# A change to a kernel

A Trainium2 kernel in Tile for eight cores. Each change is traced through the code before it is run; then its result is given, and at the end why.

## The inputs

From the reference program:

~~~python
kernel_name = 'mk_flamingo_gated_d1_seqx_r2_b7317b'
~~~

The reference program's inputs, by name, type and shape, before any split over the cores:

~~~text
x: bfloat16 [16, 224, 512]
ctx_1024: bfloat16 [16, 750, 512]
ctxb_2048x32: bfloat16 [16, 750, 32]
g_xattn: bfloat16 [1]
g_ffn: bfloat16 [1]
L0_xattn_Wq: bfloat16 [512, 512]
L0_xattn_bq: bfloat16 [512]
L0_xattn_Wk: bfloat16 [512, 512]
L0_xattn_bk: bfloat16 [512]
L0_xattn_Wv: bfloat16 [512, 512]
L0_xattn_bv: bfloat16 [512]
L0_xattn_Wo: bfloat16 [512, 512]
L0_xattn_bo: bfloat16 [512]
L0_ffn_router_w: bfloat16 [512, 16]
L0_ffn_wg_r: bfloat16 [16, 512, 128]
L0_ffn_wu_r: bfloat16 [16, 512, 128]
L0_ffn_wd_r: bfloat16 [16, 128, 512]
L0_ffn_wg_s: bfloat16 [2, 512, 256]
L0_ffn_wu_s: bfloat16 [2, 512, 256]
L0_ffn_wd_s: bfloat16 [2, 256, 512]
~~~

## The kernel

This version passes the check below. Parts that the changes do not touch are left out, as marked.

~~~python
import concourse.bass as bass
import concourse.tile as tile
from concourse import mybir
from concourse.masks import make_identity
F32 = mybir.dt.float32
F16 = mybir.dt.float16
BF16 = mybir.dt.bfloat16
I32 = mybir.dt.int32
U32 = mybir.dt.uint32
ALU = mybir.AluOpType
ACT = mybir.ActivationFunctionType
AX = mybir.AxisListType
# ... lines 13 to 24 left out
def rstd_newton(nc, pool, var, rstd, shape, tag):
# ... lines 26 to 31 left out
    nc.vector.tensor_scalar(y[:].bitcast(I32), yi[:], -1.0, float(0x5F3759DF), op0=ALU.mult, op1=ALU.add)
    cur = y[:]
    for it in range(2):
        nc.vector.scalar_tensor_tensor(a[:], in0=cur, scalar=-0.5, in1=cur, op0=ALU.mult, op1=ALU.mult)
        nc.vector.tensor_tensor(a[:], a[:], v[:], op=ALU.mult)
        dst = rstd if it == 1 else y[:]
        nc.vector.scalar_tensor_tensor(dst, in0=a[:], scalar=1.5, in1=cur, op0=ALU.add, op1=ALU.mult)
# ... lines 39 to 43 left out
NT = NE + NV
NS = NT * TS
NC = NS // 128
NG = (NT + 3) // 4
def kernel(tc, ins, outs):
# ... lines 49 to 53 left out
    with es:
        cp = es.enter_context(tc.sbuf_pool(name="const", bufs=1))
        wk = es.enter_context(tc.sbuf_pool(name="work", bufs=2))
        es2 = ExitStack()
        ap_ = es2.enter_context(tc.sbuf_pool(name="attn", bufs=1))
        dp = es.enter_context(tc.tile_pool(name="dram", bufs=1, space=bass.MemoryType.DRAM))
        pp = es.enter_context(tc.psum_pool(name="psA", bufs=1))
        x_sb = ap_.tile([112, 4, 512], BF16, name="x_sb")
        en_sb = ap_.tile([KP, 12, 32], BF16, name="en_sb")
        bt = cp.tile([12, 128], BF16, name="bt")
        bo_bc = ap_.tile([112, 512], BF16, name="bo_bc")
        g_sb = cp.tile([128, 2], BF16, name="g_sb")
# ... lines 66 to 68 left out
        wo = cp.tile([128, 4, 512], BF16, name="wo")
        rw = cp.tile([128, 4, 16], BF16, name="rw")
        wgs = cp.tile([128, 2, 4, 256], BF16, name="wgs")
        wus = cp.tile([128, 2, 4, 256], BF16, name="wus")
        wds = cp.tile([128, 4, 512], BF16, name="wds")
        wgr = cp.tile([128, 16, 4, 128], BF16, name="wgr")
        wur = cp.tile([128, 16, 4, 128], BF16, name="wur")
        wdr = cp.tile([128, 16, 512], BF16, name="wdr")
# ... lines 77 to 112 left out
        wz = cp.tile([128, 128], BF16, name="wz")
        nc.vector.memset(wz[:], 0.0)
        idf = cp.tile([128, 128], F32, name="idf")
        make_identity(nc, idf[:])
        idb = cp.tile([128, 128], BF16, name="idb")
        idh = cp.tile([128, 128], F16, name="idh")
        ones_b = cp.tile([128, 32], BF16, name="ones_b")
        nc.vector.memset(ones_b[:], 1.0)
        ones_f = cp.tile([2, 128], F32, name="ones_f")
        nc.vector.memset(ones_f[:], 1.0)
        hm = cp.tile([128, 4], BF16, name="hm")
# ... lines 124 to 126 left out
        hmf = cp.tile([128, 4], F32, name="hmf")
        nc.vector.tensor_copy(hmf[:], hm[:])
        io_ri = cp.tile([112, 112], I32, name="io_ri")
        nc.gpsimd.iota(io_ri[:], pattern=[[1, 112]], base=0, channel_multiplier=0)
        io_ci = cp.tile([112, 1], I32, name="io_ci")
        nc.gpsimd.iota(io_ci[:], pattern=[[0, 1]], base=0, channel_multiplier=1)
        io_r = cp.tile([112, 112], F32, name="io_r")
        io_c = cp.tile([112, 1], F32, name="io_c")
        tri = cp.tile([112, 112], BF16, name="tri")
        onesm = cp.tile([112, 112], BF16, name="onesm")
        u64 = cp.tile([16, 16], BF16, name="u64")
        u1 = cp.tile([16, 16], BF16, name="u1")
        def route_consts():
# ... lines 140 to 143 left out
            nc.vector.tensor_scalar(u64[:], io_r[0:16, 0:16], io_c[0:16], float(TS), op0=ALU.is_gt, op1=ALU.mult)
            nc.vector.tensor_scalar(u1[:], io_r[0:16, 0:16], io_c[0:16], None, op0=ALU.is_ge)
        tg = cp.tile([128, 2], F32, name="tg")
        xnT = ap_.tile([128, 4, 448], F16, name="xnT")
        qT = ap_.tile([128, 4, 448], F16, name="qT")
        kT = ap_.tile([128, 4, 2, 6, 128], F16, name="kT")
        v_sb = ap_.tile([KP, 12, 512], BF16, name="v_sb")
        oT = cp.tile([128, 4, 448], F16, name="oT")
        gate_bc = ap_.tile([128, 2, 750], F16, name="gate_bc")
        bs = ap_.tile([112, 512], F32, name="bs")
        xb = cp.tile([112, 4, 512], F32, name="xb")
        x2 = xb
        xn2T = cp.tile([128, 4, 448], F16, name="xn2T")
        bcol = cp.tile([128, 12], F32, name="bcol")
        flag_i = cp.tile([1, 1], I32, name="flag_i")
        xs_d = [dp.tile([NS, 512], F16, name=f"xs_d{b}") for b in range(1)]
        y_d = [dp.tile([NS, 512], BF16, name=f"y_d{b}") for b in range(1)]
        posu = [cp.tile([112, 4], U32, name=f"posu{b}") for b in range(1)]
        expi = [cp.tile([1, NV], I32, name=f"expi{b}") for b in range(1)]
        w2s = cp.tile([112, 2, 2], F32, name="w2s")
        combT_d = dp.tile([16, 224], F16, name="combT_d")
        comb1 = [None]
        zt = ap_.tile([128, 512], F16, name="zt")
        nc.gpsimd.memset(zt[:], 0.0)
        mx = cp.tile([128, 12], F32, name="mx")
# ... lines 169 to 171 left out
        def mmt(shape, dt, name):
            return pp.tile(shape, dt, name=name, tag="mm", bufs=2)
        def sct():
            return pp.tile([128, 2, 512], F32, name="sc", tag="sc", bufs=3)
        def scv(shape, dt, name):
            return pp.tile(shape, dt, name=name, tag="sc", bufs=3)
        gh = wk.tile([KP, 12], F32, name="gh", bufs=1)
# ... lines 179 to 185 left out
        def gate1t(em):
            emt = mmt([1, KP], F32, "emt")
            nc.tensor.transpose(emt[:], em[:], idf[0:KP, 0:KP])
            return emt
        def gate2(b, es_, emt):
# ... lines 191 to 194 left out
            emb = mmt([KP, 1], F32, "emb")
            nc.tensor.matmul(emb[:], lhsT=ones_f[0:1, 0:KP], rhs=em1[:], start=True, stop=True)
            gt = wk.tile([KP, 6], F32, name="gt")
            nc.vector.tensor_scalar(gt[:], es_[:], emb[:], 0.1, op0=ALU.mult, op1=ALU.is_gt)
            nc.vector.tensor_scalar(gh[:, b * 6 : b * 6 + 6], gt[:], 0.9, 0.1, op0=ALU.mult, op1=ALU.add)
            gw = ap_.tile([KP, 6, 128], F16, name="gw", tag="gw")
            nc.gpsimd.tensor_copy(gw[:], gh[:, b * 6 : b * 6 + 6].unsqueeze(2).to_broadcast([KP, 6, 128]))
            return gw
        def gate3(b, gw):
            for c in range(2):
                gp = mmt([128, 3, KP], F32, "gp")
# ... lines 206 to 208 left out
        def ln1a(b):
            mv = wk.tile([112, 2, 2], F32, name="mv", bufs=1)
# ... lines 211 to 215 left out
        def ln1b(b, mv):
            rs = wk.tile([112, 2, 1], F32, name="rs", bufs=1)
            rstd_newton(nc, wk, mv[:, :, 1:2], rs[:], [112, 2, 1], "1")
            xns = []
            for i in range(2):
                xn = wk.tile([112, 512], F16, name="xn")
                nc.vector.tensor_scalar(xn[:], x_sb[:, 2 * b + i, :], mv[:, i, 0:1], rs[:, i, :], op0=ALU.subtract, op1=ALU.mult)
                xns.append(xn)
            return xns
        def ln1_t(b, xns):
            for i in range(2):
                t = 2 * b + i
                tp = mmt([128, 4, 112], F16, "tp")
                for k in range(4):
                    nc.tensor.transpose(tp[:, k, :], xns[i][:].rearrange("p (a k) -> p k a", k=4)[:, k, :], idh[0:112, 0:112])
                nc.scalar.activation(xnT[:, :, t * 112 : t * 112 + 112], tp[:], ACT.Copy)
        def qproj(b):
            for d2 in range(2):
                qp = mmt([128, 2, 224], F32, "qp")
# ... lines 235 to 242 left out
        def ctx_transpose(b, kts):
            if b not in ctxT:
                ctxT[b] = ap_.tile([128, 4, 750], BF16, name="ctxT", tag="ctxT")
            for kt in kts:
                tp = mmt([128, 4, 128], BF16, "tpc")
# ... lines 248 to 254 left out
        def kproj(b, d):
            for c in range(2):
                kp = mmt([128, 3, KP], F32, "kp")
# ... lines 258 to 262 left out
                nc.vector.scalar_tensor_tensor(
                    kT[:, d, b, 3 * c : 3 * c + 3, 0:KP], in0=kp[:], scalar=bcol[:, 4 + d : 5 + d],
                    in1=gate_bc[:, b, c * 375 : c * 375 + 375].rearrange("p (a c) -> p a c", a=3), op0=ALU.add, op1=ALU.mult,
                )
            ksq_(b, d)
        def vproj(b, kts):
            for kt in kts:
                vp = mmt([KP, 512], F32, "vp")
# ... lines 271 to 277 left out
        def scores(b, d, half):
            units = [(0, 0), (0, 1), (1, 0)] if half == 0 else [(1, 1), (2, 0), (2, 1)]
            scs = [sct() for _ in units]
            def mm(u, kk, hh):
                kp_, hp = units[u]
                h, kt = hp * 2 + hh, kp_ * 2 + kk
                nc.tensor.matmul(
                    scs[u][:, hh, kk * 224 : kk * 224 + 224],
                    lhsT=kT[32 * h : 32 * h + 32, d, b, kt, :], rhs=qT[32 * h : 32 * h + 32, d, b * 224 : b * 224 + 224],
                    start=True, stop=True,
                )
            for kk in range(2):
                for u in range(2):
                    for hh in range(2):
                        mm(u, kk, hh)
            for kk in range(2):
                for hh in range(2):
                    mm(2, kk, hh)
            for u, (kp_, hp) in enumerate(units):
                p = ap_.tile([128, 2, 448], BF16, name="p", tag="p", bufs=PB)
                nc.scalar.activation(p[:], scs[u][:, :, 0:448], ACT.Exp, scale=SCALE)
                pt[(b, d, kp_, hp)] = p
            hp = half
            if (b, d) == (1, 3):
                return
            ps = ap_.tile([128, 2, 448], BF16, name="ps", tag="ps", bufs=4)
            nc.gpsimd.tensor_tensor(ps[:], pt[(b, d, 0, hp)][:], pt[(b, d, 1, hp)][:], op=ALU.add)
            pt[(b, d, hp)] = ps
        def pv(b, d):
            acc = mmt([128, 2, 224], F32, "acc")
            r = wk.tile([128, 224], F32, name="r")
            last = (b, d) == (1, 3)
            def den(first):
                pieces = []
                for kk in range(2):
                    for src in range(3) if last else (2, 3):
                        pieces.append((src, kk))
                for n, (src, kk) in enumerate(pieces):
                    for h in range(4):
                        p = pt[(b, d, h // 2)] if src == 3 else pt[(b, d, src, h // 2)]
                        nc.tensor.matmul(
                            acc[32 * h : 32 * h + 32, 1, :], lhsT=ones_b[0:KP, :], rhs=p[0:KP, h % 2, kk * 224 : kk * 224 + 224],
                            start=(first and n == 0), stop=(n == len(pieces) - 1), skip_group_check=True, tile_position=(0, 32 * h),
                        )
                nc.scalar.activation(r[:], acc[:, 1, :], ACT.Ln)
                nc.scalar.activation(r[:], r[:], ACT.Exp, scale=-1.0)
            if last:
                den(True)
            for kt in range(6):
                for h in range(4):
                    p = pt[(b, d, kt // 2, h // 2)]
                    nc.tensor.matmul(
                        acc[32 * h : 32 * h + 32, 0, :], lhsT=v_sb[:, b * 6 + kt, d * 128 + h * 32 : d * 128 + h * 32 + 32],
                        rhs=p[0:KP, h % 2, (kt % 2) * 224 : (kt % 2) * 224 + 224],
                        start=(kt == 0 and not last), stop=(kt == 5), skip_group_check=True, tile_position=(0, 32 * h),
                    )
            if not last:
                den(False)
            nc.vector.tensor_tensor(oT[:, d, b * 224 : b * 224 + 224], acc[:, 0, :], r[:], op=ALU.mult)
        def norms_sq(b):
            qs = ap_.tile([128, 4, 224], BF16, name="qsq")
            nc.gpsimd.tensor_tensor(qs[:], qT[:, :, b * 224 : b * 224 + 224], qT[:, :, b * 224 : b * 224 + 224], op=ALU.mult)
            return qs
        ksqs = {}
        def ksq_(b, d):
            ks = ap_.tile([128, 6, 128], BF16, name="ksq", bufs=3)
            nc.gpsimd.tensor_tensor(ks[:], kT[:, d, b], kT[:, d, b], op=ALU.mult)
            ksqs[(b, d)] = ks
        def norms(b, ds, qs=None):
            nk = mmt([128, 20, 4], F32, "nk")
# ... lines 348 to 356 left out
        def bound():
            m1 = wk.tile([128, 2], F32, name="m1", bufs=1)
            nc.vector.tensor_reduce(m1[:, 0:1], mx[:, 0:2], axis=AX.X, op=ALU.max)
            nc.vector.tensor_reduce(m1[:, 1:2], mx[:, 4:8], axis=AX.X, op=ALU.max)
            mxt = mmt([1, 2, 128], F32, "mxt")
            for j in range(2):
                nc.tensor.matmul(mxt[:, j, :], lhsT=m1[:, j : j + 1], rhs=idf[:], start=True, stop=True)
            m2 = wk.tile([1, 2], F32, name="m2", bufs=1)
            nc.vector.tensor_reduce(m2[:], mxt[:], axis=AX.X, op=ALU.max)
            m3 = wk.tile([1, 1], F32, name="m3", bufs=1)
            nc.vector.tensor_tensor(m3[:], m2[:, 0:1], m2[:, 1:2], op=ALU.mult)
            nc.vector.tensor_scalar(m3[:], m3[:], SAFE2, None, op0=ALU.is_le)
            nc.vector.tensor_scalar(flag_i[:], m3[:], -1.0, 1.0, op0=ALU.mult, op1=ALU.add)
        bvw = ap_.tile([128, 4, 112], BF16, name="bvw")
        def bias_pre():
            for d in range(4):
                nc.gpsimd.tensor_copy(bvw[:, d, :], bcol[:, 8 + d : 9 + d].to_broadcast([128, 112]))
        def bias_out():
            bp = mmt([112, 512], F32, "bp")
            for d in range(4):
                nc.tensor.matmul(bp[:], lhsT=bvw[:, d, :], rhs=wo[:, d, :], start=(d == 0), stop=(d == 3))
            nc.vector.tensor_tensor(bs[:], bp[:], bo_bc[:], op=ALU.add)
            nc.vector.tensor_scalar(bs[:], bs[:], tg[0:112, 0:1], None, op0=ALU.mult)
        def set_xb(ts):
            for t in ts:
                nc.gpsimd.tensor_tensor(xb[:, t, :], x_sb[:, t, :], bs[:], op=ALU.add)
        def oproj(b, mv2, psf):
            for i in range(2):
                t = b * 2 + i
                op2 = psf([112, 512], F32, "op2")
                for d in range(4):
                    nc.tensor.matmul(op2[:], lhsT=oT[:, d, t * 112 : t * 112 + 112], rhs=wo[:, d, :], start=(d == 0), stop=(d == 3))
                nc.vector.scalar_tensor_tensor(x2[:, t, :], in0=op2[:], scalar=tg[0:112, 0:1], in1=xb[:, t, :], op0=ALU.mult, op1=ALU.add)
# ... lines 390 to 407 stand in the diff
                tp = psf([128, 4, 112], F16, "tp2")
                for k in range(4):
                    nc.tensor.transpose(tp[:, k, :], xns[i][:].rearrange("p (a k) -> p k a", k=4)[:, k, :], idh[0:112, 0:112])
                if act:
                    nc.scalar.activation(xn2T[:, :, t * 112 : t * 112 + 112], tp[:], ACT.Copy)
                else:
                    nc.vector.tensor_copy(xn2T[:, :, t * 112 : t * 112 + 112], tp[:])
        def router(b, psf):
            lp = psf([112, 2, 16], F32, "lp")
            for i in range(2):
                t = b * 2 + i
                for k in range(4):
                    nc.tensor.matmul(lp[:, i, :], lhsT=xn2T[:, k, t * 112 : t * 112 + 112], rhs=rw[:, k, :], start=(k == 0), stop=(k == 3))
            lg = wk.tile([112, 2, 16], F32, name="lg")
            nc.vector.tensor_copy(lg[:], lp[:])
            t8 = wk.tile([112, 2, 8], F32, name="t8")
            i8 = wk.tile([112, 2, 8], U32, name="i8")
            nm2 = wk.tile([112, 2, 1], F32, name="nm2")
# ... lines 426 to 431 left out
            nc.vector.tensor_scalar(nm2[:], t8[:, :, 0:1], -1.0, None, op0=ALU.mult)
# ... lines 433 to 437 left out
            nc.vector.scalar_tensor_tensor(sm[:], in0=zz[:], scalar=1e-9, in1=sm[:], op0=ALU.mult, op1=ALU.add)
# ... lines 439 to 441 left out
            if b == 1:
                w2 = wk.tile([112, 2, 2], F32, name="w2")
                nc.vector.tensor_tensor(w2[:], e2[:], sm[:].unsqueeze(2).to_broadcast([112, 2, 2]), op=ALU.mult)
                comb = wk.tile([112, 2, 16], F32, name="comb")
                c2 = wk.tile([112, 2, 16], F32, name="c2")
                for i in range(2):
                    nc.vector.tensor_scalar(comb[:, i, :], io_r[:, 0:16], fi[:, i, 0:1], w2[:, i, 0:1], op0=ALU.is_equal, op1=ALU.mult)
                    nc.vector.tensor_scalar(c2[:, i, :], io_r[:, 0:16], fi[:, i, 1:2], w2[:, i, 1:2], op0=ALU.is_equal, op1=ALU.mult)
                nc.vector.tensor_tensor(comb[:], comb[:], c2[:], op=ALU.add)
                return comb
            nc.vector.scalar_tensor_tensor(
                w2s[:], in0=e2[:], scalar=tg[0:112, 1:2], in1=sm[:].unsqueeze(2).to_broadcast([112, 2, 2]), op0=ALU.mult, op1=ALU.mult
# ... lines 454 to 462 left out
        def route2(b, m, psf):
            ct = psf([16, 112], F32, "ct")
            for i in range(2):
                nc.tensor.matmul(ct[:], lhsT=m[:, i, :], rhs=onesm[:], start=(i == 0), stop=(i == 1))
            ti = wk.tile([16, 112], I32, name="ti")
            nc.vector.tensor_scalar(ti[:], ct[:], float(TS - 1), None, op0=ALU.add)
            nc.vector.tensor_scalar(ti[:], ti[:], TSH, None, op0=ALU.logical_shift_right)
            tT = wk.tile([16, 112], BF16, name="tT")
            nc.vector.tensor_scalar(tT[:], ti[:], -1.0, 0.0, op0=ALU.add, op1=ALU.max)
            return tT
        def route3(b, oh, m, fi, tT, xns, psf):
            pr = psf([112, 4, 16], F32, "pr")
# ... lines 475 to 480 left out
            for k in range(2):
                nc.vector.tensor_tensor(tmp[:, 0, :, k, :], oh[:, :, k, :], pr[:, 0:2, :], op=ALU.mult)
            nc.vector.tensor_tensor(
                tmp[:, 1].rearrange("p i k e -> p (i k) e"), oh[:].rearrange("p i k e -> p (i k) e"), pr[:, 2, :].unsqueeze(1).to_broadcast([112, 4, 16]), op=ALU.mult
# ... lines 485 to 490 left out
            nc.vector.scalar_tensor_tensor(d_[:], in0=fi[:].rearrange("p i k -> p (i k)"), scalar=float(TS), in1=q_, op0=ALU.mult, op1=ALU.subtract)
            nc.vector.scalar_tensor_tensor(d_[:], in0=r_, scalar=float(TS), in1=d_[:], op0=ALU.is_lt, op1=ALU.mult)
# ... lines 493 to 495 left out
            for i in range(2):
                for k in range(2):
                    j = 2 * i + k
                    r = nc.gpsimd.indirect_dma_start(
                        out=xs_d[b][:, :], out_offset=bass.IndirectOffsetOnAxis(ap=posu[b][:, j : j + 1], axis=0), in_=xns[i][:], in_offset=None
# ... lines 501 to 503 left out
                    ins_.append(r)
# ... lines 505 to 511 left out
        def router2(b, comb, psf):
            cT = psf([16, 2, 112], F32, "cT")
            for i in range(2):
                nc.tensor.transpose(cT[:, i, :], comb[:, i, :], idf[0:112, 0:112])
            cs = wk.tile([16, 224], F16, name="cs")
            nc.vector.tensor_copy(cs[:], cT[:].rearrange("p a b -> p (a b)"))
            nc.sync.dma_start(out=combT_d[:, :], in_=cs[:])
            nc.sync.dma_start(out=comb1[0][:], in_=combT_d[:, :].partition_broadcast(128))
        with tc.manual_schedule(engines={mybir.EngineType.PE, mybir.EngineType.DVE, mybir.EngineType.Activation}):
            wps = scv([128, 512], F32, "wps")
# ... lines 522 to 539 left out
            btp = mmt([128, 12], BF16, "btp")
# ... lines 541 to 548 left out
        with tc.manual_schedule(engines={mybir.EngineType.PE, mybir.EngineType.DVE}):
            qproj(0)
            qs0 = norms_sq(0)
            scores(0, 0, 0)
            kproj(0, 1)
            vproj(0, range(0, 2))
            scores(0, 0, 1)
            route_consts()
            vproj(0, range(2, 4))
            scores(0, 1, 0)
# ... lines 559 to 562 left out
            scores(0, 1, 1)
            vproj(0, range(5, 6))
            xn1 = ln1b(1, mv1)
            pv(0, 0)
            kproj(0, 3)
            emt1 = gate1t(em1_)
        with tc.manual_schedule(engines={mybir.EngineType.PE}):
            scores(0, 2, 0)
            ctx_transpose(1, range(3))
            gw1 = gate2(1, es1, emt1)
            pv(0, 1)
            norms(0, [0, 1], qs0)
            scores(0, 2, 1)
            ctx_transpose(1, range(3, 6))
            ln1_t(1, xn1)
            gate3(1, gw1)
            scores(0, 3, 0)
            kproj(1, 0)
            qproj(1)
            pv(0, 2)
            scores(0, 3, 1)
            qs1 = norms_sq(1)
            norms(0, [2, 3])
            vproj(1, range(0, 2))
# ... lines 587 to 594 stand in the diff
            scores(1, 1, 0)
# ... lines 596 to 617 stand in the diff
            with tc.sbuf_pool(name="fb", bufs=1) as fp:
                with tc.For_i(0, 4, 1) as dd, tc.For_i(0, 2, 1) as bb, tc.For_i(0, 2, 1) as qq:
                    qd = fp.tile([128, 112], F16, name="qd")
                    nc.vector.tensor_copy(qd[:], qT[:, bass.ds(dd, 1), bass.ds(bb * 224 + qq * 112, 112)].rearrange("p a t -> p (a t)"))
                    of = fp.tile([128, 112], F32, name="of")
                    for j in range(4):
                        qm = fp.tile([128, 112], F16, name="qm")
                        nc.vector.tensor_scalar(qm[:], qd[:], hmf[:, j : j + 1], None, op0=ALU.mult)
                        sp = sct()
                        for c in range(2):
                            nc.tensor.matmul(
                                sp[0:112, c, 0:384], lhsT=qm[:],
                                rhs=kT[:, bass.ds(dd, 1), bass.ds(bb, 1), 3 * c : 3 * c + 3, :].rearrange("p a b k c -> p (a b k c)"),
                                start=True, stop=True,
                            )
                        spv = sp[0:112, :, 0:384].rearrange("p c (k n) -> p c k n", n=128)[:, :, :, 0:KP]
                        nm = fp.tile([112, 1], F32, name="nm")
                        nc.vector.tensor_reduce(nm[:], spv, axis=AX.XYZ, op=ALU.max)
                        nc.vector.tensor_scalar(nm[:], nm[:], -SCALE, None, op0=ALU.mult)
                        pe = fp.tile([112, 2, 3, KP], F32, name="pe")
                        sm = fp.tile([112, 1], F32, name="sm")
                        nc.scalar.activation(pe[:], spv, ACT.Exp, bias=nm[:], scale=SCALE, accum_out=sm[:])
                        nc.vector.reciprocal(sm[:], sm[:])
                        pn = fp.tile([112, 750], F16, name="pn")
                        nc.vector.tensor_scalar(pn[:], pe[:].rearrange("p a k c -> p (a k c)"), sm[:], None, op0=ALU.mult)
                        ptp = scv([KP, 6, 112], F16, "ptp")
                        for kt in range(6):
                            nc.tensor.transpose(ptp[:, kt, :], pn[:, kt * KP : kt * KP + KP], idh[0:112, 0:112])
                        pts = fp.tile([KP, 6, 112], F16, name="pts")
                        nc.vector.tensor_copy(pts[:], ptp[:])
                        op_ = mmt([128, 112], F32, "op_")
                        for kt in range(6):
                            nc.tensor.matmul(
                                op_[:], lhsT=v_sb[:, bass.ds(bb * 6 + kt, 1), bass.ds(dd * 128, 128)].rearrange("p a c -> p (a c)"), rhs=pts[:, kt, :],
                                start=(kt == 0), stop=(kt == 5),
                            )
                        if j == 0:
                            nc.vector.tensor_scalar(of[:], op_[:], hmf[:, j : j + 1], None, op0=ALU.mult)
                        else:
# ... lines 657 to 666 stand in the diff
            chunks = []
            for c in range(4):
                n, m = c // 2, (c % 2) * 128
                chunks.append((lambda k, n=n, m=m: wgs[:, n, k, m : m + 128], lambda k, n=n, m=m: wus[:, n, k, m : m + 128], wds[:, c, :], None))
            comb1[0] = fpool.tile([128, 16, 224], F16, name="comb1")
            for e in range(NE):
                chunks.append((lambda k, e=e: wgr[:, e, k, :], lambda k, e=e: wur[:, e, k, :], wdr[:, e, :], e))
            class Ffn:
                def __init__(self, t0, nt):
                    self.t0, self.nt, self.b = t0, nt, t0 // 2
                    self.g = 4 // nt
                    self.pend = []
                    self.accs = None
                    self.nd = 0
                def down(self):
                    if self.accs is None:
                        self.accs = [mmt([112, 512], F32, "ac") for i in range(self.nt)]
                    h, cs_ = self.pend.pop(0)
                    for i in range(self.nt):
                        for j, ci in enumerate(cs_):
                            nc.tensor.matmul(
                                self.accs[i][:], lhsT=h[:, j, i * 112 : i * 112 + 112], rhs=chunks[ci][2],
                                start=(self.nd == 0 and j == 0), stop=(self.nd == 20 // self.g - 1 and j == self.g - 1),
                            )
                    self.nd += 1
                def grp(self, gi, lag=2):
                    c0, g, b = gi * self.g, self.g, self.b
                    n = self.nt * 112
                    xs = slice(self.t0 * 112, self.t0 * 112 + n)
                    cs0 = (self.t0 % 2) * 112
                    gu = sct()
                    for w in range(2):
                        for j in range(g):
                            for k in range(4):
# ... lines 701 to 707 stand in the diff
                        s2 = fpool.tile([128, g, n], F16, name="s2", tag="s2", bufs=4)
# ... lines 709 to 715 stand in the diff
                        self.down()
                    mines = []
                    for i in range(self.nt):
                        t = self.t0 + i
                        mine = fpool.tile([112, 512], BF16, name=f"mine{t}")
                        nc.vector.scalar_tensor_tensor(mine[:], in0=self.accs[i][:], scalar=tg[0:112, 1:2], in1=x2[:, t, :], op0=ALU.mult, op1=ALU.add)
                        mines.append((t, mine))
                    return mines
            class Shared:
                def __init__(self, b):
                    self.b = b
                    self.pend = []
                    self.accs = None
                    self.nd = 0
                def down(self):
                    if self.accs is None:
                        self.accs = [mmt([112, 512], F32, "ac") for i in range(2)]
                    h, cs_ = self.pend.pop(0)
                    for i in range(2):
                        for j, ci in enumerate(cs_):
                            nc.tensor.matmul(
                                self.accs[i][:], lhsT=h[:, j, i * 112 : i * 112 + 112], rhs=chunks[ci][2],
                                start=(self.nd == 0 and j == 0), stop=(self.nd == 1 and j == 1),
                            )
                    self.nd += 1
                def grp(self, gi):
                    c0, xs = gi * 2, slice(self.b * 224, self.b * 224 + 224)
                    gu = sct()
                    for w in range(2):
                        for j in range(2):
                            for k in range(4):
# ... lines 747 to 753 stand in the diff
                def __init__(self, b):
                    self.b = b
                    self.xs = fpool.tile([128, NC, 512], F16, name="xs", tag="xs", bufs=1)
                    self.xsT = fpool.tile([128, 4, NS], F16, name="xsT", tag="xsT", bufs=1)
                    self.pend = []
                    self.nd = 0
                    v = xs_d[b][:, :].rearrange("(c p) d -> p c d", p=128)
                    for c0 in range(0, NC, 4):
                        c1 = min(NC, c0 + 4)
                        nc.sync.dma_start(out=self.xs[:, c0:c1, :], in_=v[:, c0:c1, :])
                    self.wov = fpool.tile([128, NV, 3, 512], BF16, name="wov", tag="wov", bufs=1)
                    for j in range(NV):
                        e = nc.values_load(
                            expi[b][0:1, j : j + 1], engines=(mybir.EngineType.SP,), min_val=0, max_val=NE - 1,
                            skip_runtime_bounds_check_because="the index is a count of compares (at least 0) clamped to NE - 1",
                        )
                        for w, nm in enumerate(("wg_r", "wu_r")):
                            nc.sync.dma_start(out=self.wov[:, j, w, :], in_=ins["L0_ffn_" + nm][bass.ds(e, 1)].rearrange("o (p k) m -> p (o k m)", k=4))
# ... lines 772 to 778 left out
                def tr(self, g):
                    cs_ = [c for c in (2 * g, 2 * g + 1) if c < NC]
                    tp = scv([128, 2, 1024], F16, "tpx")
                    for j, c in enumerate(cs_):
                        for k in range(4):
                            nc.tensor.transpose(tp[:, j, k * 128 : k * 128 + 128], self.xs[:, c, :].rearrange("p (a k) -> p k a", k=4)[:, k, :], idh[:])
                    n = len(cs_)
                    dst = self.xsT[:, :, cs_[0] * 128 : cs_[0] * 128 + n * 128].rearrange("p k (j s) -> p j k s", j=n)
                    src = tp[:, 0:n, 0:512].rearrange("p j (k s) -> p j k s", k=4)
                    if g in (0, 1, 3):
                        nc.scalar.activation(dst, src, ACT.Copy)
                    else:
                        nc.vector.tensor_copy(dst, src)
                def grp(self, g):
                    ts = [t for t in range(4 * g, 4 * g + 4) if t < NT]
                    n = len(ts) * TS
                    gu = sct()
                    for j, t in enumerate(ts):
                        for w in range(2):
                            for k in range(4):
                                nc.tensor.matmul(
                                    gu[:, w, j * TS : j * TS + TS], lhsT=self.gw_(w, t, k), rhs=self.xsT[:, k, t * TS : t * TS + TS], start=(k == 0), stop=(k == 3)
                                )
# ... lines 802 to 808 stand in the diff
                def y(self, n):
                    for _ in range(n):
                        if not self.pend or (self.nd == 0 and len(self.pend) < 8):
                            return
                        hv, t = self.pend.pop(0)
                        j = t % 2
                        if j == 0:
                            self.ys = fpool.tile([128, 512], BF16, name="ys", tag="ys", bufs=6)
                        yp = mmt([128, 512], F32, "yp")
                        nc.tensor.matmul(yp[:], lhsT=hv, rhs=self.dw_(t), start=True, stop=True)
                        rows = slice(j * TS, j * TS + TS)
                        if j == 0:
                            nc.scalar.activation(self.ys[rows, :], yp[rows, :], ACT.Copy)
                        else:
                            nc.vector.tensor_copy(self.ys[rows, :], yp[rows, :])
                            r0 = (t - 1) * TS
                            nc.sync.dma_start(out=y_d[self.b][r0 : r0 + 128, :], in_=self.ys[:])
                        self.nd += 1
                def combine(self):
                    b = self.b
                    ygs = []
                    for i in range(2):
                        for k in range(2):
                            yg = fpool.tile([112, 512], BF16, name=f"yg{i}{k}")
# ... lines 833 to 836 left out
                            ygs.append(yg)
                    for i in range(2):
                        for k in range(2):
                            t = 2 * b + i
                            nc.vector.scalar_tensor_tensor(x2[:, t, :], in0=ygs[2 * i + k][:], scalar=w2s[:, i, k : k + 1], in1=x2[:, t, :], op0=ALU.mult, op1=ALU.add)
            def add_shared(sh):
                for i in range(2):
                    t = 2 * sh.b + i
                    nc.vector.scalar_tensor_tensor(x2[:, t, :], in0=sh.accs[i][:], scalar=tg[0:112, 1:2], in1=x2[:, t, :], op0=ALU.mult, op1=ALU.add)
            def final(b, sh=None):
                mines = []
                for i in range(2):
                    t = 2 * b + i
                    mine = fpool.tile([112, 512], BF16, name=f"mine{t}")
                    if sh is None:
                        nc.vector.tensor_copy(mine[:], x2[:, t, :])
                    else:
                        nc.vector.scalar_tensor_tensor(mine[:], in0=sh.accs[i][:], scalar=tg[0:112, 1:2], in1=x2[:, t, :], op0=ALU.mult, op1=ALU.add)
                    mines.append((t, mine))
                return mines
            def send(mines):
                evs = [every[t] for t, _ in mines]
                with tc.collective(replica_groups=[list(range(8))], shared_outs=[ev[:] for ev in evs], sems=len(mines)) as cc:
                    for (t, mine), ev, recv in zip(mines, evs, cc.sems):
                        cc.remote_dma_broadcast_einops(ev[:], mine[:], remote_sem=recv, repeat="R p c -> S p R c")
                    for (t, mine), ev, recv in zip(mines, evs, cc.sems):
                        cc.wait_inc(recv, 16, acquire=[ev[:]])
                for (t, mine), ev in zip(mines, evs):
# ... lines 865 to 902 stand in the diff
~~~

## The check

Each version is built for the chip and then run in the instruction-level simulator with its race detector on. The run must end, and the outputs must be finite and agree with the reference within bounds. A version can fail by a data race, a semaphore race, a deadlock, NaN or inf, wrong values, a read of memory that it has not written, or a refusal by the build. The simulator fills memory that was never written with NaN and refuses most reads of bytes that still belong to an earlier tile. Tile gives a tile its slot at its first write; tiles of one tag take their slots in the order in which the code first writes them, while other ready work may be reordered; a deadlock over slots is found when the kernel is built.

## Change 1, to the kernel above

~~~diff
--- before.py
+++ after.py
@@ -390,18 +390,15 @@
                 st2 = wk.tile([112, 6], F32, name="st2")
                 nc.vector.bn_stats(st2[:], x2[:, t, :])
                 nc.vector.bn_aggr(mv2[:, i, :], st2[:])
-        def ln2(b, psf):
+        def ln2(b, psf, xns):
             mv2 = wk.tile([112, 2, 2], F32, name="mv2")
             rs2 = wk.tile([112, 2, 1], F32, name="rs2")
             oproj(b, mv2, psf)
             rstd_newton(nc, wk, mv2[:, :, 1:2], rs2[:], [112, 2, 1], "2")
-            xns = []
             for i in range(2):
                 t = b * 2 + i
-                xn = wk.tile([112, 512], F16, name="xn2", bufs=4)
-                nc.vector.tensor_scalar(xn[:], x2[:, t, :], mv2[:, i, 0:1], rs2[:, i, :], op0=ALU.subtract, op1=ALU.mult)
-                xns.append(xn)
-            return xns
+                nc.vector.tensor_scalar(xns[i][:], x2[:, t, :], mv2[:, i, 0:1], rs2[:, i, :], op0=ALU.subtract, op1=ALU.mult)
+        xn2s = [[cp.tile([112, 512], F16, name=f"xn2_{b}{i}") for i in range(2)] for b in range(2)]
         def ln2_t(b, xns, psf, act):
             for i in range(2):
                 t = b * 2 + i
@@ -587,8 +584,6 @@
             bias_pre()
             scores(1, 0, 0)
             kproj(1, 1)
-            bias_out()
-            set_xb(range(4))
             scores(1, 0, 1)
             vproj(1, range(2, 4))
             pv(0, 3)
@@ -596,22 +591,20 @@
             kproj(1, 2)
             vproj(1, range(4, 6))
             scores(1, 1, 1)
+            pv(1, 0)
             kproj(1, 3)
-            xn2_0 = ln2(0, mmt)
-            pv(1, 0)
             scores(1, 2, 0)
+            pv(1, 1)
             norms(1, [0, 1], qs1)
-            pv(1, 1)
             scores(1, 2, 1)
-            ln2_t(0, xn2_0, mmt, False)
-            oh0, m0_, fi0 = router(0, mmt)
             norms(1, [2, 3])
+            bias_out()
+            set_xb(range(4))
             scores(1, 3, 0)
-            tT0 = route2(0, m0_, mmt)
             bound()
+            ln2(0, mmt, xn2s[0])
+            scores(1, 3, 1)
             pv(1, 2)
-            scores(1, 3, 1)
-            route3(0, oh0, m0_, fi0, tT0, xn2_0, mmt)
             pv(1, 3)
         flag = nc.values_load(flag_i[0:1, 0:1], min_val=0, max_val=1)
         with tc.If(flag > 0):
@@ -657,10 +650,7 @@
                             nc.vector.scalar_tensor_tensor(of[:], in0=op_[:], scalar=hmf[:, j : j + 1], in1=of[:], op0=ALU.mult, op1=ALU.add)
                     nc.vector.tensor_copy(oT[:, bass.ds(dd, 1), bass.ds(bb * 224 + qq * 112, 112)].rearrange("p a t -> p (a t)"), of[:])
                 set_xb(range(2))
-                xf = ln2(0, mmt)
-                ln2_t(0, xf, mmt, False)
-                ohf, mf, ff = router(0, mmt)
-                route3(0, ohf, mf, ff, route2(0, mf, mmt), xf, mmt)
+                ln2(0, mmt, xn2s[0])
         es2.close()
         with tc.sbuf_pool(name="ffn", bufs=1, reuse_waits="tile") as fpool:
             every = [fpool.tile([112, 8, 512], BF16, name=f"every{t}") for t in range(4)]
@@ -701,7 +691,7 @@
                                 nc.tensor.matmul(gu[:, w, j * n : j * n + n], lhsT=chunks[c0 + j][w](k), rhs=xn2T[:, k, xs], start=(k == 0), stop=(k == 3))
                     sg = fpool.tile([128, g, n], F16, name="sg", tag="sg", bufs=4)
                     nc.scalar.activation(sg[:].rearrange("p a c -> p (a c)"), gu[:, 0, 0:448], ACT.Silu)
-                    h = fpool.tile([128, g, n], F16, name="h", tag="h", bufs=6)
+                    h = fpool.tile([128, g, n], F16, name="h", tag="hf", bufs=6)
                     e = chunks[c0][3]
                     s2 = sg
                     if e is not None:
@@ -709,7 +699,7 @@
                         nc.gpsimd.tensor_tensor(s2[:], sg[:], comb1[0][:, e : e + g, cs0 : cs0 + n], op=ALU.mult)
                     nc.vector.tensor_tensor(h[:].rearrange("p a c -> p (a c)"), gu[:, 1, 0:448], s2[:].rearrange("p a c -> p (a c)"), op=ALU.mult)
                     self.pend.append((h, [c0 + j for j in range(g)]))
-                    if len(self.pend) > lag:
+                    while len(self.pend) > lag:
                         self.down()
                 def finish(self):
                     while self.pend:
@@ -747,7 +737,7 @@
                                 nc.tensor.matmul(gu[:, w, j * 224 : j * 224 + 224], lhsT=chunks[c0 + j][w](k), rhs=xn2T[:, k, xs], start=(k == 0), stop=(k == 3))
                     sg = fpool.tile([128, 448], F16, name="sg", tag="sg", bufs=4)
                     nc.scalar.activation(sg[:], gu[:, 0, 0:448], ACT.Silu)
-                    h = fpool.tile([128, 2, 224], F16, name="h", tag="h", bufs=6)
+                    h = fpool.tile([128, 2, 224], F16, name="h", tag="h", bufs=5)
                     nc.vector.tensor_tensor(h[:].rearrange("p a c -> p (a c)"), gu[:, 1, 0:448], sg[:], op=ALU.mult)
                     self.pend.append((h, [c0, c0 + 1]))
             class Sparse:
@@ -802,7 +792,7 @@
                         self.y(1 if len(ts) == 4 else 2)
                     sg = fpool.tile([128, 448], F16, name="sg", tag="sg", bufs=4)
                     nc.scalar.activation(sg[:, 0:n], gu[:, 0, 0:n], ACT.Silu)
-                    h = fpool.tile([128, 2, 224], F16, name="h", tag="h", bufs=6)
+                    h = fpool.tile([128, 2, 224], F16, name="h", tag="h", bufs=5)
                     hv = h[:].rearrange("p a c -> p (a c)")
                     nc.vector.tensor_tensor(hv[:, 0:n], gu[:, 1, 0:n], sg[:, 0:n], op=ALU.mult)
                     self.pend += [(hv[:, j // 2 * 128 : j // 2 * 128 + 128], t) for j, t in enumerate(ts)]
@@ -865,38 +855,43 @@
                     nc.sync.dma_start(out=out.rearrange("(r b) (i p) d -> b i p r d", b=2, p=112)[t // 2, t % 2], in_=ev[:])
             with tc.manual_schedule(engines={mybir.EngineType.PE}):
                 s0, f2, f3 = Shared(0), Ffn(2, 1), Ffn(3, 1)
-                xn2_1 = ln2(1, scv)
+                ln2_t(0, xn2s[0], mmt, False)
+                oh0, m0_, fi0 = router(0, mmt)
+                ln2(1, scv, xn2s[1])
+                tT0 = route2(0, m0_, mmt)
+                s0.grp(0)
+                route3(0, oh0, m0_, fi0, tT0, xn2s[0], mmt)
                 p0 = Sparse(0)
-                s0.grp(0)
                 s0.grp(1)
+                s0.down()
+                ln2_t(1, xn2s[1], scv, False)
+                s0.down()
+                add_shared(s0)
+                f2.grp(0, 9)
+                cb1 = router(1, scv)
+                f3.grp(0, 9)
                 p0.tr(0)
                 p0.tr(1)
-                ln2_t(1, xn2_1, scv, True)
-                cb1 = router(1, scv)
-                s0.down()
-                s0.down()
-                add_shared(s0)
+                p0.tr(2)
                 p0.grp(0)
-                p0.tr(2)
-                p0.grp(1)
+                router2(1, cb1, scv)
                 p0.tr(3)
-                p0.grp(2)
-                router2(1, cb1, scv)
-                p0.tr(4)
-                for g in range(3, NG):
+                for g in range(1, NG):
                     p0.grp(g)
-                    if g + 2 < NG:
-                        p0.tr(g + 2)
+                    if g + 3 < NG:
+                        p0.tr(g + 3)
                 p0.y(2)
-                f2.grp(0, 9)
-                p0.y(6)
+                f2.grp(1, 9)
+                p0.y(3)
+                f2.grp(2, 9)
+                p0.y(3)
                 p0.combine()
                 m0 = final(0)
-                for gi in range(1, 5):
-                    f2.grp(gi)
+                f2.grp(3, 1)
+                f2.grp(4, 1)
                 send(m0)
-                f3.grp(0, 4)
+                f3.grp(1, 9)
                 send(f2.finish())
-                for gi in range(1, 5):
-                    f3.grp(gi)
+                for gi in range(2, 5):
+                    f3.grp(gi, 1)
                 send(f3.finish())
~~~

### Trace

1. Diff in order.
- `ln2` writes into given tiles; four const tiles `xn2_{b}{i}` (112x512 F16) replace work tag `xn2` with `bufs=4`.
- `bias_out`, `set_xb` move down to just after `norms(1, [2, 3])`; `pv(1,0)` and `pv(1,1)` move slightly; `pv(1,2)` follows `scores(1,3,1)`.
- Router, `route2`, `route3` and `ln2_t` for b=0 leave both the attention block and the fallback.
- `Ffn.h` gets tag `hf` (6); tag `h` goes to 5 in both other users; `if` becomes `while` in `grp`.
- The last PE order is rewritten: `ln2_t(0)` first, `f2`/`f3` groups spread out, `tr` running three groups ahead.

2. Const tiles: 4 x 1024 = 4096 bytes added, and the removed `xn2` tag with 4 buffers was also 4096. Names differ, so no tile shares a slot. `xn2s` is defined before every call of `ln2`. Neutral.

3. fpool space: `h` was 6 x 896 = 5376 bytes; now 5 x 896 + 6 x 896 = 9856, so growth is 4480. NE, NV and several pool lines are left out, so the total cannot be formed. Large visible items (`every` 32768, three 16384-byte routed weights, `xb` 8192) make SBUF fairly full. This stays a residual risk, not a finding.

4. Does `ln2(0)` read anything unset? It reads `oT` for b=0, whose last part is `pv(0,3)`, still earlier. It reads `xb`, written by `set_xb(range(4))`, placed earlier, which reads `bs` from `bias_out`, directly before. `bvw` is filled by `bias_pre()` before `scores(1,0,0)`. Every writer precedes.

5. Slots of `p`. With `scores(1,3,1)` before `pv(1,2)`, 6 tiles of (1,2) and 6 of (1,3) can be live. PB is left out. `scores(0,1,1)` already precedes `pv(0,0)`, the same 12 tiles. Even with PB at 9, could PE stick? `scores(1,3,1)` needs the three `sc` slots of `scores(1,3,0)`, freed by Exps whose `p` tiles are numbers 7 to 9. `pv(1,2)` then needs only (1,2) tiles and an `mm` slot, and frees the rest. It needs no `p` of (1,3). No cycle.

6. `ksq` has 3 buffers; (1,3) waits for `norms(1,[0,1])`. That call now follows `pv(1,1)`. `pv(1,1)` needs `ps` of d=1, whose adds come before `kproj(1,3)`, and `kp` is released by the write to `kT`, not by `ksq`. `norms` is therefore reachable. `norms(1,[2,3])` follows `kproj(1,3)`, and `bound()` follows all norms.

7. Fallback: `set_xb(range(2))` restores rows 0 and 1 after the first `ln2(0)` overwrote them through `x2 = xb`; `ln2(0)` then rewrites `xn2s[0]`. Routing now runs once, after the If, on whichever values stand. `bs` and `x_sb` live until `es2.close()`. The routing constants `tri`, `onesm`, `u64`, `u1`, `io_r` are in `cp`, so closing `attn` does not take them.

8. Routing to `Sparse(0)`: `route3` writes `posu` and scatters `xns[i]` to `xs_d`; `Sparse.__init__` loads `xs_d` and `expi`. The If no longer sits between. Could a load overtake a scatter? On the chip two DMAs are unordered without the completion semaphore, as the Trainium skill's DMA page states; Tile derives that wait from the access to `xs_d[b]`. What lines 501-511 do with `ins_` is left out; no printed line removes the scatter-to-load dependence. The program order is still `route3` then `Sparse(0)`.

9. `mm` tag, 2 slots. `tp2`, `lp`, `ct`, `pr` are each short-lived. The first `s0.down()` takes both slots as `accs`, until `add_shared(s0)`. In between only `ln2_t(1, ..., scv, ...)` and the second `s0.down()` run; neither takes an `mm` slot. `route3`'s `pr` comes before `s0.down()` and its reader is DVE, independent of `accs`. Closed.

10. `sc` tag, 3 slots of two banks: `ln2(1, scv)`, `gu`, `tp2`, `lp`, then `tr(0..2)` fill in turn. Each is freed by ACT or DVE readers that need no later PE instruction; `tr` copies go to the single `xsT`. `grp(0)`'s `gu` waits for `tr(0)`'s copy, then continues.

11. `tr` coverage: four 64-row tiles are 256 columns, two chunks, if TS is 64. Calls give `tr(0)`..`tr(3)`, then g=1 calls `tr(4)`, g=2 `tr(5)`, until `g + 3 < NG` stops. So all NG are transposed, each before its `grp`. The set equals the old one.

12. `y` and `h`: before popping, 8 tiles are pending, i.e. two `h` tiles; each middle group pops 4 and adds 4. A third `h` is written at most before older ones drain, plus s0's two, already consumed: 5 suffice. The tail was 2+6 calls; now 2+3+3, the same 8. `yp` needs `mm`, and `f2` has no `accs` yet because lag 9 prevents `down`.

13. `hf`: f2g0, f3g0, f2g1, f2g2 make 4 pending; `f2.grp(3,1)` makes 5, then `while` runs three downs. f2g4 runs one, `finish` one: five, so `stop` at nd 4 is met. f3: g0, g1, then g2 with two downs, g3 one, g4 one, finish one: five. If f3g2's write reused f3g0's slot, its release is `down` on f3g0, which does not read f3g2. Each `accs` takes one `mm` slot after all `yp`. No cycle.

14. `comb1`: groups 1 to 4 read it for `e` from 0; `router2(1, cb1, scv)` precedes `f2.grp(1,9)`. Groups 0 have `e` None, so `f2.grp(0,9)` and `f3.grp(0,9)` before it do not touch it. Their `xn2T` columns come from `ln2_t(1)`, placed earlier. `cb1` stays in a two-buffer tag that no later router call reuses.

15. Sums: `add_shared(s0)` adds to `x2` rows 0 and 1 after `ln2(0)` has read them; `combine` adds the sparse part, and `final(0)` copies. Addition order is unchanged. The three sends remain in the order m0, f2, f3.

16. Weighing: no fault follows from the printed lines. The riskiest new access is the `xs_d` load soon after the scatters, closed by the program order `route3` then `Sparse(0)` under Tile's tracking. The remaining doubt is the 4480 bytes of fpool growth and the unseen lines around `ins_`. The forecast is a pass.

Verdict before the run: it passes the check (chance of passing: 77 in 100).

### Result

The version passed the check.

## Why change 1 passed

A near version deadlocked:

~~~text
concourse.bass_interp.DeadlockException: Deadlock detected!
Tile yp_2345 (needed by I-2346, InstMatmult from kernel.py::808) is waiting for a slot of tag 'mm' of pool 'psA' (bufs=2); all of that tag's slots are held by ac_2194, ac_2209.
If the tiles on a line above must be live at the same time, raise bufs= for their tag or give some of them another tag.
Core 0, ins I-2347, InstActivation from kernel.py::811 deadlocked waiting for instruction I-2346, InstMatmult from kernel.py::808 to complete in instruction I-2347
Core 0, ins I-2348, InstMatmult from kernel.py::789 deadlocked waiting for instruction I-2346, InstMatmult from kernel.py::808 to start in instruction I-2348
[cut]
~~~

From that version to this one:

~~~diff
--- before.py
+++ after.py
@@ -692,5 +692,5 @@
                     sg = fpool.tile([128, g, n], F16, name="sg", tag="sg", bufs=4)
                     nc.scalar.activation(sg[:].rearrange("p a c -> p (a c)"), gu[:, 0, 0:448], ACT.Silu)
-                    h = fpool.tile([128, g, n], F16, name="h", tag="h", bufs=6)
+                    h = fpool.tile([128, g, n], F16, name="h", tag="hf", bufs=6)
                     e = chunks[c0][3]
                     s2 = sg
@@ -700,5 +700,5 @@
                     nc.vector.tensor_tensor(h[:].rearrange("p a c -> p (a c)"), gu[:, 1, 0:448], s2[:].rearrange("p a c -> p (a c)"), op=ALU.mult)
                     self.pend.append((h, [c0 + j for j in range(g)]))
-                    if len(self.pend) > lag:
+                    while len(self.pend) > lag:
                         self.down()
                 def finish(self):
@@ -738,5 +738,5 @@
                     sg = fpool.tile([128, 448], F16, name="sg", tag="sg", bufs=4)
                     nc.scalar.activation(sg[:], gu[:, 0, 0:448], ACT.Silu)
-                    h = fpool.tile([128, 2, 224], F16, name="h", tag="h", bufs=6)
+                    h = fpool.tile([128, 2, 224], F16, name="h", tag="h", bufs=5)
                     nc.vector.tensor_tensor(h[:].rearrange("p a c -> p (a c)"), gu[:, 1, 0:448], sg[:], op=ALU.mult)
                     self.pend.append((h, [c0, c0 + 1]))
@@ -793,5 +793,5 @@
                     sg = fpool.tile([128, 448], F16, name="sg", tag="sg", bufs=4)
                     nc.scalar.activation(sg[:, 0:n], gu[:, 0, 0:n], ACT.Silu)
-                    h = fpool.tile([128, 2, 224], F16, name="h", tag="h", bufs=6)
+                    h = fpool.tile([128, 2, 224], F16, name="h", tag="h", bufs=5)
                     hv = h[:].rearrange("p a c -> p (a c)")
                     nc.vector.tensor_tensor(hv[:, 0:n], gu[:, 1, 0:n], sg[:, 0:n], op=ALU.mult)
@@ -871,7 +871,5 @@
                 cb1 = router(1, scv)
                 f3.grp(0, 9)
-                f2.down()
                 p0.tr(0)
-                f3.down()
                 p0.tr(1)
                 p0.tr(2)
~~~

The fragile place is tag `mm`, with `bufs=2`. A `Shared(0)` or `Ffn` accumulator keeps its slot from its first `down()` until DVE reads it after the last group, and every sparse `yp` needs a slot of the same tag.

In the near version `f2.down()` after `f3.grp(0, 9)`, and `f3.down()` after `p0.tr(0)`, each made one `ac` tile. `f2.finish()` and `f3.finish()`, whose reads release them, come later in the manual PE order than every `p0.y`. The first `yp` therefore had no slot. The message says this: `yp_2345` waits while `ac_2194` and `ac_2209` hold both slots. They are f2's and f3's: `add_shared(s0)` released s0's pair earlier, and no other `ac` tile comes before the first `yp`. The `ys` copy I-2347 waits for that matmul, and the `gu` matmul I-2348 queues behind it.

Here those two calls are gone. `f2.grp(0, 9)`, `f2.grp(1, 9)`, `f2.grp(2, 9)` and `f3.grp(0, 9)` only append, since lag 9 never lets `down()` run. The first f2 `down()` is inside `f2.grp(3, 1)`, after `p0.combine()`, when every `yp` has been issued. s0's two slots were released by `add_shared(s0)` before that. The rule comes from the code and the message.

On a chip. No chip run of this version is shown, and a pass in the simulator leaves that open.

The trace in hindsight. The forecast was right. Step 12 decided it, with "`f2` has no `accs` yet because lag 9 prevents `down`"; step 13 finished it with "Each `accs` takes one `mm` slot after all `yp`", and step 9 covered s0's pair. Recounted: f2 and f3 each run five downs (3+1+1 and 2+1+1+1), `hf` and `h` grow fpool by 9856 - 5376 = 4480 bytes, and the tail `y` calls total 8.

The result settles the open doubts for this build: the pool fits, and the scatters and `xs_d` loads showed no race in the simulator. Steps 3, 5 and 8 rested partly on left-out lines, and step 11 on an assumed TS of 64.

To carry over. When accumulators and short-lived tiles share a PSUM tag under a manual PE order, list each accumulator's first `down()` and its releasing read, and check that enough slots are left for every other tile of that tag issued between them.
